# A change to a kernel

A Trainium2 kernel in raw Bass. Each change is traced through the code before it is run; then its result is given, and at the end why.

## The inputs

The reference program's inputs, by name, type and shape:

~~~text
x: float32 [8, 512, 256]
condB_zX: float32 [8]
condB_zY: float32 [8]
condB_zR: float32 [8]
itok_B_0_2: int32 [8]
L0_ffn_router_weight: float32 [256, 8]
L0_ffn_gate_up_proj: float32 [8, 256, 512]
L0_ffn_gate_up_proj_bias: float32 [8, 512]
L0_ffn_down_proj: float32 [8, 256, 256]
L0_ffn_down_proj_bias: float32 [8, 256]
L1_cond_W1: float32 [256, 64]
L1_cond_b1: float32 [64]
L1_cond_v: float32 [64]
L1_ffn_kernel: bfloat16 [256, 256]
L1_ffn_input_scale: float32 [1]
L1_ffn_kernel_scale: float32 [1]
L1_ffn_bias: bfloat16 [256]
~~~

## The kernel

This version passes the check below. Parts that the changes do not touch are left out, as marked.

~~~python
from contextlib import ExitStack
import concourse.bass as bass
from concourse import mybir
ALU = mybir.AluOpType
ACT = mybir.ActivationFunctionType
AX = mybir.AxisListType
F32 = mybir.dt.float32
F32R = mybir.dt.float32r
BF16 = mybir.dt.bfloat16
I32 = mybir.dt.int32
U32 = mybir.dt.uint32
P = 128
# ... lines 13 to 17 left out
def later(n, s, k, unroll, count):
    if isinstance(n, int) and n == count - 1:
        return None
    return n + 1, (s + 1) % unroll, k + (1 if s == unroll - 1 else 0)
def straight(count, unroll, step):
    for n in range(count):
        step(n, n % unroll, n // unroll)
def ds(i, n=1):
    return bass.ds(i, n)
def wait_count(eng, semaphore, count):
    if not isinstance(count, int) or count > 0:
        eng.wait_ge(semaphore, count)
def wait_alone(eng, semaphore, count, passed, passed_count):
    eng.wait_ge(passed, passed_count)
    eng.wait_ge(semaphore, count)
# ... lines 33 to 36 left out
def adaln_ffn_kernel(nc, x, zx, zy, zr, kinds, router_w, gate_up_w, gate_up_b, down_w, down_b,
                     w1, b1, v, ffn_k, in_scale, k_scale, ffn_b, out):
    B, S, H = x.shape
    E = router_w.shape[1]
    I = down_w.shape[1]
# ... lines 42 to 44 left out
    TB = S // P
    LAST_B, HALF = B - 1, S // P // 2
    NT = B * TB
    KH, KI = H // P, I // P
    assert B == E and H == I == F == 256 and TB == 4 and B % 2 == 0
    UNROLL = 8
    NB = (2 * B * S - E) // P + E
    T = B * S
    PAIR = 2
    PAIRED = (NB - 2) // 2 * 2
    steps = [[n, n + 1] for n in range(0, PAIRED, 2)] + [[n] for n in range(PAIRED, NB)]
    STEPS = len(steps)
    step_of = {n: g for g, blocks in enumerate(steps) for n in blocks}
    step_first = lambda g: steps[g][0] if 0 <= g < STEPS else (NB if g >= STEPS else 0)
    YR = 4
    FS = 4
# ... lines 61 to 66 stand in the diff
    assert QS == 4
    x_v = x.rearrange("b (t p) h -> b p t h", p=P)
    out_v = out.rearrange("b (t p) h -> b p t h", p=P)
    gate_up_v = gate_up_w.rearrange("e (k p) f -> e p k f", p=P)
    down_v = down_w.rearrange("e (k p) h -> e p k h", p=P)
    regions = nc.dram_tensor("regions", [E * CAP + P, W], F32).ap()
    y_rows = nc.dram_tensor("y_rows", [2 * T, H], F32).ap()
    y_v = y_rows.rearrange("(b t p c) h -> b p t c h", p=P, t=TB, c=2)
    with ExitStack() as ctx:
        def sem(name):
            return ctx.enter_context(nc.semaphore(name))
        def memory(scope):
            return lambda name, shape, dt=F32: scope.enter_context(nc.sbuf_tensor(name, shape, dt))
        gu_banks = ctx.enter_context(nc.psum_tensor("gu_banks", [P, 4, 512], F32))
        bank = [gu_banks[:, i] for i in range(4)] + [
            ctx.enter_context(nc.psum_tensor(f"bank{i}", [P, 512], F32)) for i in range(4, 8)]
        sb = memory(ctx)
        X = sb("X", [P, NT, H])
        tok_w = sb("tok_w", [P, 2, NT])
        ident = sb("ident", [P, P])
        with ExitStack() as ab:
# ... lines 88 to 90 left out
            dn_hi = sb("dn_hi", [P, E, KI, H], F32R)
            dn_lo = sb("dn_lo", [P, E, KI, H], F32R)
            gu_bias = sb("gu_bias", [P, E, GU])
            dn_bias = sb("dn_bias", [P, E, H], F32R)
            ones2 = sb("ones2", [P, P], F32R)
            block_expert = sb("block_expert", [1, NB], I32)
# ... lines 97 to 102 stand in the diff
                x_lo = sb("x_lo", [P, 2, TB, H + 2], F32R)
                uT = sb("uT", [P, KH, S])
                raw_db = sb("raw_db", [P, E * H // P])
                flat_db = sb("flat_db", [P, 2, E * H // P], F32R)
                diff_f = uT[:].rearrange("p k s -> p (k s)")[:, 0:5 * P].rearrange("p (m c) -> p m c", c=P)
                diff = sb("diff", [P, 6, P], F32R)
                above = sb("above", [P, P], BF16)
                ones_b = sb("ones_b", [P, P], BF16)
                zs = sb("zs", [P, 5, B])
# ... lines 112 to 114 left out
                best_i = sb("best_i", [P, TB, 8], U32)
# ... lines 116 to 119 left out
                pick = sb("pick", [P, 2, TB, E])
                placed = sb("placed", [P, 2, TB, E])
                follow = sb("follow", [P, E, TB + 1], BF16)
                chosen_by = sb("chosen_by", [P, 2, E, TB + 1], BF16)
                so_far = sb("so_far", [P, 2, E, TB + 1], BF16)
# ... lines 125 to 144 stand in the diff
                rows = sb("rows", [P, UNROLL, W])
                rowT_hi = sb("rowT_hi", [P, 2, PAIR * H], F32R)
                rowT_lo = sb("rowT_lo", [P, 2, PAIR * H], F32R)
                gu_sum = sb("gu_sum", [P, 2, PAIR * I])
                gate = sb("gate", [P, PAIR * I])
# ... lines 150 to 154 left out
                outs = sb("outs", [P, UNROLL, H])
                kind_row = sb("kind_row", [1, 4, B])
                kind_row_i = sb("kind_row_i", [1, 2, B], I32)
# ... lines 158 to 164 left out
                counts_i = sb("counts_i", [P, TB], I32)
                ones_f = sb("ones_f", [P, P])
                row_no = sb("row_no", [P, 2], I32)
                col_no = sb("col_no", [P, 2, R], I32)
# ... lines 169 to 181 left out
        sb = memory(ctx)
# ... lines 183 to 199 left out
        with ExitStack() as c1:
            sb = memory(c1)
            picks = sb("picks", [P, YR, TB, 2, H])
            xT = sb("xT", [P, 2, KH, S])
            hidden = sb("hidden", [A, 2, S])
        with ExitStack() as c2:
            sb = memory(c2)
            gaps_rhs = sb("gaps_rhs", [P, B, TB, P], F32R)
            probs = sb("probs", [P, S])
            probs_hi = sb("probs_hi", [P, 2, S], F32R)
            probs_lo = sb("probs_lo", [P, 2, S], F32R)
            fall = sb("fall", [P, S])
            falls = sb("falls", [P, 2, S], F32R)
# ... lines 213 to 220 left out
            quantT = sb("quantT", [P, KH, S], BF16)
# ... lines 222 to 234 left out
        lap_ready = sem("lap_ready")
        pair_psum = sem("pair_psum")
        pair_read = sem("pair_read")
        flow_step = sem("flow_step")
        u_ready = sem("u_ready")
        scattered = [sem(f"scattered{i}") for i in range(FS)]
# ... lines 241 to 252 left out
        bias_placed = sem("bias_placed")
        gu_bias_loaded = sem("gu_bias_loaded")
        sum_ready = sem("sum_ready")
        route_step = sem("route_step")
        so_far_ready = sem("so_far_ready")
# ... lines 258 to 264 stand in the diff
        odds_step = sem("odds_step")
        odds_ready = sem("odds_ready")
        experts_ready = sem("experts_ready")
        rows_loaded = [sem(f"rows_loaded{i}") for i in range(UNROLL)]
        rowT_psum = sem("rowT_psum")
        rowT_hi_ready = sem("rowT_hi_ready")
        rowT_lo_ready = sem("rowT_lo_ready")
# ... lines 272 to 281 left out
        outs_stored = [sem(f"outs_stored{i}") for i in range(UNROLL)]
# ... lines 283 to 347 left out
        result_stored = [sem(f"result_stored{i}") for i in range(2)]
        ZX, ZY, ZR, ZRN, SLOPE = range(5)
        lap = [bank[0], bank[1]]
        pair = [bank[2], bank[3]]
        SELF = 5
# ... lines 353 to 366 stand in the diff
        POOL_TABLES, DECAY_CLEAR = 9, 10
        score_bank = bank[6][:, 0:R]
        kind_bank = bank[7][:, 0:1]
        sums_bank = bank[3][:, H:H + 2 * TB].rearrange("p (t two) -> p t two", two=2)
        max_bank = bank[1][:, 0:R]
# ... lines 372 to 374 left out
        def _(sp):
            for i, z in enumerate((zx, zy, zr)):
                sp.dma_start(zs[:, i, :], z.partition_broadcast(P)).then_inc(z_loaded, 16)
            sp.dma_start(router_sb[:], router_w.rearrange("(k p) e -> p k e", p=P)).then_inc(router_loaded, 16)
            sp.dma_start(raw_db[:], down_b.rearrange("e (a f) -> (e a) f", a=P // E)).then_inc(bias_loaded, 16)
            def load_x(n):
                wait_count(sp, x_hi_ready, n - 3)
                sp.dma_start(X[:, n * TB:(n + 1) * TB, 0:H], x_v[n]).then_inc(x_loaded[n % 4], 16)
            def load_w(e):
                wait_count(sp, hi_ready, e - 3)
                sp.dma_start(gu_lo[:, e].bitcast(F32), gate_up_v[e]).then_inc(w_loaded[e % 4], 16)
                sp.dma_start(dn_lo[:, e].bitcast(F32), down_v[e]).then_inc(w_loaded[e % 4], 16)
# ... lines 387 to 392 left out
            sp.wait_ge(bias_step, 2)
            sp.wait_ge(bias_cleared, 1)
            for half in range(2):
                sp.dma_start(dn_bias[half:half + 1].bitcast(F32).rearrange("r e i -> r (e i)"),
                             flat_db[:, half, :].bitcast(F32)).then_inc(bias_placed, 16)
            sp.dma_start(gu_bias[:].rearrange("p e f -> p (e f)"),
                         gate_up_b.rearrange("e f -> (e f)").partition_broadcast(P)).then_inc(gu_bias_loaded, 16)
# ... lines 400 to 412 stand in the diff
                    sp.wait_ge(rowT_psum, step_of[n - UNROLL] + 1)
                    sp.wait_ge(dst_ready, n - UNROLL + 1)
# ... lines 415 to 421 stand in the diff
                             (scales[:, 1:2], k_scale.partition_broadcast(P)),
                             (bias_f[:], ffn_b.partition_broadcast(P))):
                sp.dma_start(dst, src).then_inc(c_loaded, 16)
            for dst, src in ((w1_sb[:], w1.rearrange("(k p) a -> p k a", p=P)),
# ... lines 426 to 432 stand in the diff
            def load_y(n):
                s = n % YR
                for h in range(2):
                    own = slice(h * HALF, (h + 1) * HALF)
                    if n >= YR:
                        sp.wait_ge((mix_step, mixed)[h], (3 * (n - YR) + 2, n - YR + 1)[h])
                    sp.dma_start(picks[:, s, own], y_v[n][:, own]).then_inc(y_loaded[h][s], 16)
            for n in range(B):
                load_y(n)
            for n in range(LAST_B):
                sp.wait_ge(mixed, n + 1)
                sp.dma_start(out_v[n], X[:, n * TB:(n + 1) * TB, 0:H]).then_inc(begun, 16)
            for h in range(2):
                own = slice(h * HALF, (h + 1) * HALF)
                sp.wait_ge(half_result, h + 1)
                sp.dma_start(out_v[LAST_B][:, own], X[:, LAST_B * TB:(LAST_B + 1) * TB, 0:H][:, own]).then_inc(half_stored, 16)
            sp.wait_ge(half_stored, 32)
        @block.gpsimd
        def _(pool):
            pool.memset(ident[:], 0.0).then_inc(pool_const, 1)
            pool.memset(diff_f, 0.0).then_inc(diff_step, 1)
            pool.memset(ones_b[:], 1.0).then_inc(pool_const, 1)
            pool.iota(column_i[:], [[1, E]], base=0, channel_multiplier=0).then_inc(pool_const, 1)
            pool.iota(token_i[:], [[2 * P, NT]], base=0, channel_multiplier=2).then_inc(pool_const, 1)
            pool.iota(blk_i[:], [[P, NB]], base=0, channel_multiplier=0).then_inc(pool_const, 1)
            pool.iota(base_i[:], [[CAP, E], [0, TB]], base=0, channel_multiplier=0).then_inc(pool_const, 1)
# ... lines 459 to 461 left out
            pool.affine_select(out=above[:], in_=ones_b[:], compare_op=ALU.is_gt, fill=0.0, base=0,
# ... lines 463 to 476 left out
            for n in range(B):
                pool.wait_ge(u_ready, n + 1)
                pool.wait_ge(slots_set, n + 1)
                for t in range(TB):
                    for c in range(2):
                        pool.indirect_dma_start(
                            out=regions, out_offset=bass.IndirectOffsetOnAxis(ap=slots[:, n, c, t:t + 1], axis=0),
                            in_=flow[:, n % FS, t, :], in_offset=None).then_inc(scattered[n % FS], 16)
            for m in range(NB):
                if m == 10:
# ... lines 487 to 492 left out
                    for i, (op, sign) in enumerate(((ALU.is_ge, 1), (ALU.is_ge, -1), (ALU.not_equal, 1))):
# ... lines 494 to 499 left out
                pool.indirect_dma_start(
                    out=y_rows, out_offset=bass.IndirectOffsetOnAxis(ap=slot_dst[:, m:m + 1], axis=0),
                    in_=outs[:, m % UNROLL, :], in_offset=None, bounds_check=2 * T - 1,
                    oob_is_err=False).then_inc(outs_stored[m % UNROLL], 16)
# ... lines 504 to 508 left out
            def spread_gaps(n):
                pool.tensor_tensor(gaps_rhs[:, n], max_rhs[:].bitcast(F32).unsqueeze(1).broadcast_to([P, TB, P]),
                                   spread[:, 0, n * TB:(n + 1) * TB].bitcast(F32).unsqueeze(2).broadcast_to([P, TB, P]),
                                   ALU.mult).then_inc(spread_ready, 1)
            def add_up(n):
                pool.wait_ge(ffn_sum_ready, n + 1)
                pool.wait_ge(begun, 16 * LAST_B)
                pool.dma_start(out_v[n], ffn_sum[:, n % 2], accum_op=ALU.add).then_inc(result_stored[n % 2], 16)
# ... lines 517 to 524 left out
        def _(a):
# ... lines 526 to 534 left out
            def x_rounded(n, s, k):
                a.wait_ge(x_loaded[n % 4], 16 * (n // 4 + 1))
                wait_count(a, lap_ready, 2 * (n - 1))
# ... lines 538 to 540 left out
            def flow_begun(n, s, k):
                wait_count(a, scattered[n % FS], 16 * 2 * TB * (n // FS))
                a.activation(flow[:, n % FS, :, TOKEN], token_f[:, n * TB:(n + 1) * TB], ACT.Copy)
                a.activation(flow[:, n % FS, :, 0:H], X[:, ds(n * TB, TB), 0:H], ACT.Identity, scale=zs[:, ZRN, ds(n)],
                             bias=zs[:, SLOPE, ds(n)]).then_inc(flow_ready, 1)
# ... lines 546 to 549 left out
            def transposed(n, s, k):
                wait_count(a, logits_psum, n)
                for half in range(KH):
                    a.wait_ge(uT_psum, 2 * n + half + 1)
                    a.activation(uT[:, half], uT_bank[half][:], ACT.Copy).then_inc(uT_ready, 1)
# ... lines 555 to 574 left out
            def finish_down(g):
                blocks = steps[g]
                a.wait_ge(down_psum, g + 1)
                for n in blocks:
                    wait_count(a, outs_stored[n % UNROLL], 16 * (n // UNROLL))
                first = blocks[0] % UNROLL
# ... lines 581 to 663 left out
            def pool_out_halves():
                a.wait_ge(norm_ready, LAST_B + 1)
                a.wait_ge(lifted, LAST_B)
                for h in range(2):
                    own = slice(h * HALF, (h + 1) * HALF)
# ... lines 669 to 673 left out
                    a.activation(scaled[:, own], pooled[:, own], ACT.Copy, scale=scales[:, 3:4]).then_inc(half_scaled, 1)
            def half_out(h):
                own = slice(h * HALF, (h + 1) * HALF)
                a.wait_ge(half_turned, h + 1)
                wait_count(a, ffn_psum, 2 * LAST_B)
                a.activation(quantT[:, :, h * HALF * P:(h + 1) * HALF * P],
                             bank[5 - 5 * h][:, 0:S // 2].bitcast(BF16).rearrange("p (k n) -> p k n", k=KH),
                             ACT.Copy).then_inc(half_quantT, 1)
                a.wait_ge(half_ffn, h + 1)
                a.activation(ffn[:, LAST_B % 2, own, :], bank[6 + h][:].rearrange("p (t f) -> p t f", f=F),
# ... lines 684 to 700 left out
        def _(pe):
            def step_a(n, s, k):
                pe.wait_ge(x_lo_ready, n + 1)
                wait_count(pe, pair_read, n)
                for g in range(2):
                    into = pair[g][:].rearrange("p (t h) -> p t h", h=H)
                    tiles = slice(2 * g, 2 * g + 2)
                    for half in (x_hi, x_lo):
# ... lines 709 to 716 stand in the diff
                for g in range(2):
                    own = ((FIRST, MIDDLE), (MIDDLE, LAST))[g]
                    both, one, into, source = ((AFTER, BEFORE, 1, 0), (BEFORE, AFTER, 0, 3))[g]
                    pe.matmul(lap[g][:], diff[:, both], x_hi[:, s, 1:3, 1:H + 1], start=True, stop=False)
                    for half in (x_hi, x_lo):
                        pe.matmul(lap[g][:, into * H:(into + 1) * H], diff[:, one], half[:, s, source, 1:H + 1],
                                  start=False, stop=False)
                        for t in range(2):
                            pe.matmul(lap[g][:, t * H:(t + 1) * H], diff[:, own[t]], half[:, s, 2 * g + t, 1:H + 1],
                                      start=False, stop=False)
                    mm = pe.matmul(lap[g][:], diff[:, both], x_lo[:, s, 1:3, 1:H + 1], start=False, stop=True)
# ... lines 728 to 733 stand in the diff
                for half in range(KH):
                    for t in range(TB):
                        mm = pe.transpose(uT_bank[half][:, t * P:(t + 1) * P],
                                          flow[:, n % FS, t, half * P:(half + 1) * P], ident[:])
                    mm.then_inc(uT_psum, 1)
            def route(n):
                wait_count(pe, slots_set, n - 1)
                pe.wait_ge(uT_ready, 2 * n + 2)
                for t in range(TB):
                    for half in range(KH):
                        mm = pe.matmul(logit_bank[n % 2][:, t, :], uT[:, half, t * P:(t + 1) * P], router_sb[:, half, :],
                                       start=(half == 0), stop=(half == KH - 1))
# ... lines 746 to 751 stand in the diff
            pe.wait_ge(pool_const, N_CONST_A)
# ... lines 753 to 763 stand in the diff
                wait_count(pe, rowT_lo_ready, g)
                for i, n in enumerate(steps[g]):
                    for half in range(KH):
                        mm = pe.transpose(bank[4][:, (i * KH + half) * P:(i * KH + half + 1) * P],
                                          rows[:, n % UNROLL, half * P:(half + 1) * P], ident[:])
                mm.then_inc(rowT_psum, 1)
            def split_product(acc, hi, lo, w_hi, w_lo, expert, parts, begun):
                for part in range(parts):
                    cols = slice(part * P, (part + 1) * P)
                    for left, right in ((hi, w_hi), (lo, w_hi), (hi, w_lo)):
                        mm = pe.matmul(acc, left[:, cols],
                                       right[:, ds(expert), part, :].rearrange("p e f -> p (e f)"),
# ... lines 776 to 779 left out
            def gate_up(g, i):
                d, own = g % 2, slice(i * H, (i + 1) * H)
                n = steps[g][i]
                if i == 0:
                    wait_count(pe, sum_ready, step_first(g - 1))
                    pe.wait_ge(rowT_lo_ready, g + 1)
                mm = split_product(gu_banks[:, 2 * d + i], rowT_hi[:, d, own], rowT_lo[:, d, own], gu_hi, gu_lo,
                                   experts[n], KH, False)
                mm.then_inc(gu_psum, 1)
            def next_experts(g):
                for m in steps[g]:
                    experts[m] = pe.value_load(block_expert[0:1, m:m + 1], min_val=0, max_val=E - 1)
            def act_transposed(g):
                pe.wait_ge(act_ready, g + 1)
                wait_count(pe, actT_lo_ready, g)
                for i in range(len(steps[g])):
                    for half in range(KI):
                        cols = slice((i * KI + half) * P, (i * KI + half + 1) * P)
                        mm = pe.transpose(bank[5][:, cols], act[:, cols], ident[:])
                mm.then_inc(actT_psum, 1)
            def down(g):
                pe.wait_ge(actT_lo_ready, g + 1)
                wait_count(pe, outs_ready, g - 1)
                for i, n in enumerate(steps[g]):
                    own, expert = slice(i * I, (i + 1) * I), experts.pop(n)
                    acc = bank[6 + g % 2][:, i * H:(i + 1) * H]
                    pe.matmul(acc, ones2[:], dn_bias[:, ds(expert), :].rearrange("r e h -> r (e h)"), start=True, stop=False)
                    mm = split_product(acc, actT_hi[:, own], actT_lo[:, own], dn_hi, dn_lo, expert, KI, True)
                mm.then_inc(down_psum, 1)
            pe.wait_ge(experts_ready, 1)
# ... lines 810 to 867 left out
            def exponents(n, kind):
# ... lines 869 to 871 left out
                pe.matmul(bank[0][:].rearrange("p (t n) -> p t n", n=P), ident_b[:],
                          masks[:, ds(kind), :].broadcast_to([P, TB, P]), start=False, stop=True).then_inc(gaps_psum, 1)
# ... lines 874 to 895 left out
            def pool_of(n):
                s = n % 2
                for j in range(TB):
# ... lines 899 to 901 left out
                    into, cols = bank[4 - j % 2][:, 0:H], slice(j * P, (j + 1) * P)
# ... lines 903 to 905 left out
                    pe.matmul(into, falls[:, s, cols], states[:, s, 0:H], start=False, stop=True).then_inc(pool_psum, 1)
# ... lines 907 to 965 left out
        def _(dve):
# ... lines 967 to 969 left out
            dve.tensor_scalar(zs[:, ZRN, :], zs[:, ZR, :], -1.0, None, ALU.mult).then_inc(z_step, 1)
            dve.scalar_tensor_tensor(out=zs[:, SLOPE, :], in0=zs[:, ZX, :], scalar=-2.0, in1=zs[:, ZR, :],
                                     op0=ALU.mult, op1=ALU.add).then_inc(z_step, 1)
            dve.memset(flow[:, :, :, CHOICE:W], 0.0).then_inc(z_step, 1)
            dve.memset(pad_row[:], 0.0).then_inc(z_step, 1)
# ... lines 975 to 979 left out
            dve.tensor_copy(blk_f[:], blk_i[:]).then_inc(z_step, 1)
# ... lines 981 to 983 left out
            dve.memset(pad_row[:, TOKEN:TOKEN + 1], NOWHERE)
            dve.memset(follow[:, :, 0:1], 0.0)
            dve.tensor_copy(base_b[0:1], base_i[0:1])
            dve.tensor_copy(base_f[:], base_i[:, :, 0]).then_inc(matrix_ready, 1)
# ... lines 988 to 995 left out
            dve.tensor_tensor(flat_db[:, 1, :], raw_db[:], flat_db[:, 0, :].bitcast(F32),
                              ALU.subtract).then_inc(bias_step, 1)
            def x_low(n):
                dve.wait_ge(x_hi_ready, n + 1)
                wait_count(dve, lap_ready, 2 * (n - 1))
                xn, hi, lo = X[:, n * TB:(n + 1) * TB, 0:H], x_hi[:, n % 2], x_lo[:, n % 2]
                dve.tensor_tensor(lo[:, :, 1:H + 1], xn, hi[:, :, 1:H + 1].bitcast(F32), ALU.subtract)
                dve.tensor_tensor(lo[:, :, 0:H + 2:H + 1], xn[:, :, 1:H - 1:H - 3], hi[:, :, 0:H + 2:H + 1].bitcast(F32),
                                  ALU.subtract).then_inc(x_lo_ready, 1)
            def step_a(n, s, k):
                u = flow[:, n % FS, :, 0:H]
                dve.wait_ge(flow_ready, n + 1)
# ... lines 1008 to 1034 stand in the diff
                dve.tensor_tensor(dn_lo[:, e], dn_lo[:, e].bitcast(F32), dn_hi[:, e].bitcast(F32),
                                  ALU.subtract).then_inc(w_split, 1)
            done = [0]
            def then(instruction):
                done[0] += 1
                instruction.then_inc(route_step, 1)
                dve.wait_ge(route_step, done[0])
            def best_two(n):
                dve.wait_ge(logits_psum, n + 1)
                dve.tensor_copy(logits[:], logit_bank[n % 2]).then_inc(logits_ready, 1)
                wait_alone(dve, logits_ready, n + 1, z_step, N_Z)
                for t in range(TB):
                    op = dve.max(best[:, t], logits[:, t])
                op.then_inc(best_step, 1)
                wait_alone(dve, best_step, n + 1, z_step, N_Z)
                for t in range(TB):
                    op = dve.max_index(best_i[:, t], best[:, t], logits[:, t])
                op.then_inc(index_step, 1)
                dve.wait_ge(index_step, n + 1)
                dve.tensor_copy(top[:, ds(n * TB, TB), :], best[:, :, 0:2]).then_inc(top_ready, 1)
                then(dve.tensor_copy(top_f[:], best_i[:, :, 0:2]))
                dve.tensor_copy(flow[:, n % FS, :, CHOICE], top_f[:, :, 0])
                then(dve.tensor_tensor(pick[:], expert_f[:].unsqueeze(1).unsqueeze(1).broadcast_to([P, 2, TB, E]),
                                       top_f[:].rearrange("p t c -> p c t").unsqueeze(3).broadcast_to([P, 2, TB, E]),
                                       ALU.is_equal))
                dve.wait_ge(carried, n + 1)
                then(dve.tensor_tensor(chosen_by[:, n % 2, :, 1:TB + 1].rearrange("p e t -> p t e"),
                                       pick[:, 0], pick[:, 1], ALU.add))
                dve.tensor_tensor_scan(so_far[:, n % 2].rearrange("p e t -> p (e t)"),
                                       follow[:].rearrange("p e t -> p (e t)"),
                                       chosen_by[:, n % 2].rearrange("p e t -> p (e t)"), 0.0, ALU.mult,
                                       ALU.add).then_inc(so_far_ready, 1)
                if n + 1 < B:
                    dve.wait_ge(so_far_ready, n + 1)
                    dve.tensor_copy(chosen_by[:, (n + 1) % 2, :, 0], so_far[:, n % 2, :, TB]).then_inc(carried, 1)
            def slots_of(n):
                dve.wait_ge(ranks_psum, n + 1)
                then(dve.tensor_tensor(placed[:], pick[:],
                                       rank_bank[n % 2].rearrange("p e t -> p t e").unsqueeze(1).broadcast_to([P, 2, TB, E]),
# ... lines 1074 to 1110 stand in the diff
            dve.tensor_tensor(tok_w[:, 1, :], odds[:, 1], tok_w[:, 0, :], ALU.mult).then_inc(odds_step, 1)
            def rows_low(g):
                cols = len(steps[g]) * H
                dve.wait_ge(rowT_hi_ready, g + 1)
                dve.tensor_tensor(rowT_lo[:, g % 2, 0:cols], bank[4][:, 0:cols],
                                  rowT_hi[:, g % 2, 0:cols].bitcast(F32), ALU.subtract).then_inc(rowT_lo_ready, 1)
                for n in steps[g]:
                    at = rows[:, n % UNROLL]
                    dve.scalar_tensor_tensor(out=slot_dst[:, n:n + 1], in0=at[:, CHOICE:CHOICE + 1],
                                             scalar=block_is[:, n:n + 1], in1=at[:, TOKEN:TOKEN + 1],
                                             op0=ALU.not_equal, op1=ALU.add).then_inc(dst_ready, 1)
            def biased(g, i):
                n = steps[g][i]
                expert = dve.value_load(block_expert[0:1, n:n + 1], min_val=0, max_val=E - 1)
                dve.wait_ge(gu_psum, n + 1)
                dve.tensor_tensor(gu_sum[:, :, i * I:(i + 1) * I].unsqueeze(1),
                                  gu_banks[:, 2 * (g % 2) + i].rearrange("p (o i two) -> p o two i", o=1, two=2),
                                  gu_bias[:, ds(expert), :].rearrange("p e (i two) -> p e two i", two=2),
                                  ALU.add).then_inc(sum_ready, 1)
# ... lines 1130 to 1135 left out
            def activated(g):
# ... lines 1137 to 1140 left out
                dve.scalar_tensor_tensor(out=act[:, 0:cols], in0=up[:, 0:cols], scalar=1.0, in1=gelu[:, 0:cols],
                                         op0=ALU.add, op1=ALU.mult).then_inc(act_ready, 1)
            def act_low(g):
                cols = len(steps[g]) * I
                dve.wait_ge(actT_hi_ready, g + 1)
                dve.tensor_tensor(actT_lo[:, 0:cols], bank[5][:, 0:cols], actT_hi[:, 0:cols].bitcast(F32),
                                  ALU.subtract).then_inc(actT_lo_ready, 1)
# ... lines 1148 to 1154 left out
            def tables_beside(n):
                if n == 20:
# ... lines 1157 to 1159 left out
                    table(dve.tensor_copy(kind_rep[:], kind_row[:, 0, :].unsqueeze(1).unsqueeze(3).broadcast_to([1, QS, B, TB])))
                    assert tdone[0] == KIND_STEPS
                if n == 22:
                    dve.tensor_scalar(kind_row[:, 1, :], kind_row[:, 0, :], 0.0, -2.0, ALU.is_equal, ALU.mult)
                    table(dve.tensor_scalar(kind_row[:, 2, :], kind_row[:, 0, :], 1.0, None, ALU.is_equal))
                    table(dve.tensor_tensor(kind_row[:, 1, :], kind_row[:, 1, :], kind_row[:, 2, :], ALU.subtract))
                if n == 24:
                    table(dve.tensor_scalar(kind_row_i[:, 1, :], kind_row[:, 1, :], 2.0, None, ALU.add))
                    table(dve.reciprocal(scales[:, 3:5], scales[:, 0:2]))
                    table(dve.tensor_tensor(scales[:, 2:3], scales[:, 0:1], scales[:, 1:2], ALU.mult))
# ... lines 1170 to 1253 left out
            def x_low(n):
                dve.wait_ge(X_hi_ready, n + 1)
                dve.tensor_tensor(X_lo[:, n * TB:(n + 1) * TB, 0:H], X[:, n * TB:(n + 1) * TB, 0:H],
                                  X_hi[:, n * TB:(n + 1) * TB, 0:H].bitcast(F32), ALU.subtract).then_inc(X_lo_ready, 1)
# ... lines 1258 to 1271 left out
            dve.tensor_scalar(own_max[:], ident[:, 0:R], from_left[:, P - 1:P], None, ALU.mult).then_inc(own_max_ready, 1)
# ... lines 1273 to 1281 left out
            dve.tensor_tensor(gap[:], score_col[:, 0], max_bank, ALU.subtract).then_inc(gap_col_ready, 1)
            dve.tensor_tensor(reach[:], max_bank, crossing[:], ALU.add).then_inc(reach_ready, 1)
            dve.wait_ge(reach_ready, 1)
            stat(dve.tensor_reduce(reach_max[:], reach[:], AX.X, ALU.max))
            dve.tensor_scalar(row_max[:], row_max[:], reach_max[:, 0:1], -1.0, ALU.max, ALU.mult).then_inc(max_ready, 1)
            dve.wait_ge(hi_set, 5)
            dve.wait_ge(max_ready, 1)
            dve.tensor_tensor(score_lhs[R:2 * R], score_row[R:2 * R], score_lhs[R:2 * R].bitcast(F32),
                              ALU.subtract).then_inc(lo_set, 1)
            dve.tensor_tensor(reach_lhs[R:2 * R], reach[R:2 * R].unsqueeze(1).broadcast_to([R, QS, R]),
                              reach_lhs[R:2 * R].bitcast(F32), ALU.subtract).then_inc(lo_set, 1)
            dve.tensor_tensor(max_rhs[3 * R:P], row_max[3 * R:P], max_rhs[3 * R:P].bitcast(F32),
                              ALU.subtract).then_inc(lo_set, 1)
            dve.tensor_tensor(diagonal(QS - 1), decay[:], diagonal(0).bitcast(F32), ALU.subtract).then_inc(lo_set, 1)
            def lows(n):
# ... lines 1297 to 1299 left out
                dve.tensor_tensor(probs_lo[:, s], probs[:], probs_hi[:, s].bitcast(F32),
                                  ALU.subtract).then_inc(probs_lo_ready, 1)
                dve.wait_ge(falls_ready, n + 1)
                dve.wait_ge(fall_ready, n + 1)
                dve.tensor_tensor(falls[R:2 * R, s], fall[R:2 * R], falls[R:2 * R, s].bitcast(F32),
                                  ALU.subtract).then_inc(falls_lo_ready, 1)
                dve.wait_ge(states_ready, n + 1)
                dve.tensor_tensor(states[2 * R:3 * R, s], bank[2][2 * R:3 * R, 0:H + 2],
                                  states[2 * R:3 * R, s].bitcast(F32), ALU.subtract).then_inc(states_lo_ready, 1)
            def norms(n):
# ... lines 1310 to 1314 left out
                dve.tensor_tensor(norm[:, n % 2], share[:], counts[:, ds(kind), :].rearrange("p k t -> p (k t)"),
                                  ALU.mult).then_inc(norm_ready, 1)
            def rounding(n):
# ... lines 1318 to 1323 left out
                dve.tensor_scalar(grid[:, s], grid[:, s], FP8_LEAST_NORMAL, FP8_GRID, ALU.max,
                                  ALU.mult).then_inc(grid_ready, 1)
                dve.wait_ge(grid_ready, n + 1)
                dve.tensor_tensor(lift[:], scaled[:], grid[:, s], ALU.add).then_inc(lifted, 1)
                dve.wait_ge(lifted, n + 1)
                wait_count(dve, quantT_psum, n - 1)
                dve.tensor_tensor(quant[:, s], lift[:], grid[:, s], ALU.subtract).then_inc(quant_ready, 1)
            def add_bias(n):
# ... lines 1332 to 1334 left out
                dve.tensor_tensor(ffn_sum[:, n % 2], ffn[:, n % 2], bias_f[:].unsqueeze(1).broadcast_to([P, TB, F]),
                                  ALU.add).then_inc(ffn_sum_ready, 1)
            def rounding_half(h):
                own, s = slice(h * HALF, (h + 1) * HALF), LAST_B % 2
# ... lines 1339 to 1344 left out
                dve.tensor_scalar(grid[:, s, own], grid[:, s, own], FP8_LEAST_NORMAL, FP8_GRID, ALU.max,
                                  ALU.mult).then_inc(half_round, 1)
                dve.wait_ge(half_round, 3 * h + 2)
                dve.tensor_tensor(lift[:, own], scaled[:, own], grid[:, s, own], ALU.add).then_inc(half_round, 1)
                dve.wait_ge(half_round, 3 * h + 3)
                dve.tensor_tensor(quant[:, s, own], lift[:, own], grid[:, s, own], ALU.subtract).then_inc(half_quant, 1)
            def result_half(h):
                own, s = slice(h * HALF, (h + 1) * HALF), LAST_B % 2
# ... lines 1353 to 1355 left out
                dve.tensor_tensor(ffn_sum[:, s, own], ffn[:, s, own], bias_f[:].unsqueeze(1).broadcast_to([P, HALF, F]),
                                  ALU.add).then_inc(half_sum, 1)
                dve.wait_ge(half_sum, h + 1)
                rows_of = X[:, LAST_B * TB + h * HALF:LAST_B * TB + (h + 1) * HALF, 0:H]
                dve.tensor_tensor(rows_of, rows_of, ffn_sum[:, s, own], ALU.add).then_inc(half_result, 1)
# ... lines 1361 to 1393 left out
~~~

## The check

Each version is built for the chip and then run in the instruction-level simulator with its race detector on. The run must end, and the outputs must be finite and agree with the reference within bounds. A version can fail by a data race, a semaphore race, a deadlock, NaN or inf, wrong values, a read of memory that it has not written, or a refusal by the build. The simulator fills memory that was never written with NaN and refuses most reads of bytes that still belong to an earlier tile.

## Change 1, to the kernel above

~~~diff
--- before.py
+++ after.py
@@ -61,6 +61,10 @@
     W = H + 16
     TOKEN, CHOICE = H, H + 1
     CAP = T + P
+    CUT = B - 2
+    FIRST_NB = (2 * CUT * S - E * (P - 1)) // P
+    LATE_NB = NB - FIRST_NB
+    assert FIRST_NB % 2 == 0
     NOWHERE = float(2 * 2 * T)
     R = B * TB
     QS = P // R
@@ -97,6 +101,9 @@
             block_row = sb("block_row", [1, NB], I32)
             block_is = sb("block_is", [P, NB])
             slot_dst = sb("slot_dst", [P, NB], U32)
+            slots = sb("slots", [P, B, 2, TB], U32)
+            pad_row = sb("pad_row", [P, W])
+            pads_at = sb("pads_at", [1, E], I32)
             with ExitStack() as a:
                 sb = memory(a)
                 x_hi = sb("x_hi", [P, 2, TB, H + 2], F32R)
@@ -125,20 +132,18 @@
                 base_i = sb("base_i", [P, E, TB], I32)
                 base_b = sb("base_b", [P, E, TB], BF16)
                 base_f = sb("base_f", [P, E])
-                slots = sb("slots", [P, B, 2, TB], U32)
                 slots_f = sb("slots_f", [P, 2, TB])
                 token_i = sb("token_i", [P, NT], I32)
                 token_f = sb("token_f", [P, NT])
-                pad_row = sb("pad_row", [P, W])
-                pads_at = sb("pads_at", [1, E], I32)
-                ends = sb("ends", [P, 5, E])
+                ends = sb("ends", [P, 10, E])
                 ends_i = sb("ends_i", [P, 2, E], I32)
                 column_i = sb("column_i", [P, E], I32)
                 odds = sb("odds", [P, 3, NT])
                 blk_i = sb("blk_i", [P, NB], I32)
                 blk_f = sb("blk_f", [P, NB])
-                blk_past = uT[:].rearrange("p k s -> p (k s)")[:, 0:NB * E].rearrange("p (n e) -> p n e", e=E)
-                blk_at = sb("blk_at", [P, NB])
+                blk_past = sb("blk_past", [P, FIRST_NB, E])
+                blk_at = sb("blk_at", [P, FIRST_NB])
+                above_b_tiles = sb("above_b_tiles", [P, 1536])
                 flow = sb("flow", [P, FS, TB, W])
             with ExitStack() as b_:
                 sb = memory(b_)
@@ -258,7 +263,6 @@
         carried = sem("carried")
         ranks_psum = sem("ranks_psum")
         slots_set = sem("slots_set")
-        totals_psum = sem("totals_psum")
         addresses_ready = sem("addresses_ready")
         pads_stored = sem("pads_stored")
         dst_ready = sem("dst_ready")
@@ -353,14 +357,13 @@
         uT_bank = [bank[4], bank[5]]
         logit_bank = [bank[6 + s][:, 0:TB * E].rearrange("p (t e) -> p t e", e=E) for s in range(2)]
         rank_bank = [bank[6 + s][:, 2 * TB * E:3 * TB * E].rearrange("p (e t) -> p e t", t=TB) for s in range(2)]
-        total_bank = bank[0][:, 0:E]
+        total_bank = [bank[6 + s][:, 3 * TB * E:3 * TB * E + E] for s in range(2)]
         W_DMAS, BIAS_DMAS, PLACE_DMAS = 2, 1, 2
         MIDDLE, FIRST, LAST, BEFORE, AFTER = range(5)
         N_CONST_A = 8
         DIFF_STEPS = 14
         N_Z = 11
         C_DMAS = 5
-        EARLY = 4
         at = lambda n: (n, n % UNROLL, n // UNROLL)
         stored = lambda s: 16 * len(range(s, NB, UNROLL))
         KIND_STEPS = 2
@@ -400,13 +403,11 @@
             sp.wait_ge(matrix_ready, 3)
             sp.dma_start(regions[E * CAP:E * CAP + P, :], pad_row[:]).then_inc(pads_stored, 16)
             sp.wait_ge(addresses_ready, 1)
-            for e in range(E):
-                at = sp.value_load(pads_at[0:1, e:e + 1], min_val=0, max_val=E * CAP - P)
-                sp.dma_start(regions[ds(at, P), :], pad_row[:]).then_inc(pads_stored, 16)
-            sp.wait_ge(addresses_ready, 2)
-            for s in range(FS):
-                sp.wait_ge(scattered[s], 16 * 2 * TB * (B // FS))
-            sp.wait_ge(pads_stored, 16 * (E + 1))
+            for n in range(CUT):
+                if n + FS >= CUT:
+                    sp.wait_ge(scattered[n % FS], 16 * 2 * TB * (n // FS + 1))
+            sp.wait_ge(pads_stored, 16)
+            sp.wait_ge(lap_ready, 2 * B)
             def load_rows(n):
                 row = sp.value_load(block_row[0:1, n:n + 1], min_val=0, max_val=E * CAP)
                 if n >= UNROLL:
@@ -415,7 +416,14 @@
                 sp.dma_start(rows[:, n % UNROLL, :], regions[ds(row, P), :]).then_inc(rows_loaded[n % UNROLL], 16)
             for n in range(UNROLL):
                 load_rows(n)
-            sp.wait_ge(rowT_lo_ready, 1)
+            sp.wait_ge(addresses_ready, 2)
+            for e in range(E):
+                at = sp.value_load(pads_at[0:1, e:e + 1], min_val=0, max_val=E * CAP - P)
+                sp.dma_start(regions[ds(at, P), :], pad_row[:]).then_inc(pads_stored, 16)
+            for n in range(UNROLL, 2 * UNROLL):
+                load_rows(n)
+            for s in range(FS):
+                sp.wait_ge(scattered[s], 16 * 2 * TB * (B // FS))
             for dst, src in ((kind_row_i[:, 0, :], kinds.rearrange("(o b) -> o b", o=1)),
                              (k_raw[:], ffn_k.rearrange("(k p) f -> p k f", p=P)),
                              (scales[:, 0:1], in_scale.partition_broadcast(P)),
@@ -426,7 +434,11 @@
                              (b1_sb[:], b1.rearrange("(a o) -> a o", o=1)),
                              (v_sb[:], v.rearrange("(a o) -> a o", o=1))):
                 sp.dma_start(dst, src).then_inc(w1_loaded, 16)
-            for n in range(UNROLL, NB):
+            for n in range(2 * UNROLL, FIRST_NB):
+                load_rows(n)
+            sp.wait_ge(pads_stored, 16 * (E + 1))
+            sp.wait_ge(addresses_ready, 3)
+            for n in range(FIRST_NB, NB):
                 load_rows(n)
             for s in range(UNROLL):
                 sp.wait_ge(outs_stored[s], stored(s))
@@ -709,8 +721,6 @@
                         pe.matmul(into, diff[:, SELF], half[:, s, tiles, 0:H], start=(half is x_hi), stop=False)
                         mm = pe.matmul(into, diff[:, SELF], half[:, s, tiles, 2:H + 2], start=False, stop=(half is x_lo))
                     mm.then_inc(pair_psum, 1)
-                if n >= 2:
-                    ranks(n - 2)
                 if n >= 1:
                     u_transposed(n - 1)
                 wait_count(pe, u_ready, n)
@@ -728,6 +738,7 @@
                     mm.then_inc(lap_ready, 1)
                 if n >= 1:
                     route(n - 1)
+                    ranks(n - 1)
             def u_transposed(n):
                 pe.wait_ge(u_ready, n + 1)
                 wait_count(pe, uT_ready, 2 * n)
@@ -746,6 +757,8 @@
                 mm.then_inc(logits_psum, 1)
             def ranks(n):
                 pe.wait_ge(so_far_ready, n + 1)
+                if n == CUT - 1 or n == B - 1:
+                    pe.matmul(total_bank[n % 2], ones_b[:], so_far[:, n % 2, :, TB], start=True, stop=True)
                 pe.matmul(rank_bank[n % 2], above[:], chosen_by[:, n % 2, :, 1:TB + 1], start=True, stop=False)
                 pe.matmul(rank_bank[n % 2], ones_b[:], so_far[:, n % 2, :, 0:TB], start=False, stop=False)
                 pe.matmul(rank_bank[n % 2], ones_b[:], base_b[:], start=False, stop=True).then_inc(ranks_psum, 1)
@@ -753,11 +766,9 @@
             pe.wait_ge(matrix_ready, 3)
             pe.wait_ge(router_loaded, 16)
             straight(B, 2, step_a)
-            ranks(B - 2)
             u_transposed(B - 1)
             route(B - 1)
             ranks(B - 1)
-            pe.matmul(total_bank, ones_b[:], so_far[:, (B - 1) % 2, :, TB], start=True, stop=True).then_inc(totals_psum, 1)
             def rows_transposed(g):
                 for i, n in enumerate(steps[g]):
                     pe.wait_ge(rows_loaded[n % UNROLL], 16 * (n // UNROLL + 1))
@@ -1008,27 +1019,21 @@
                 dve.tensor_tensor(u, u, X[:, ds(n * TB, TB), 0:H], ALU.mult).then_inc(flow_step, 1)
                 if n + 1 < B:
                     x_low(n + 1)
-                if n >= 2:
-                    slots_of(n - 2)
+                if n >= 1:
+                    split(n - 1)
+                    best_two(n - 1)
                 dve.wait_ge(pair_psum, 2 * n + 2)
-                dve.wait_ge(flow_step, 2 * n + 1)
-                for g in range(2):
-                    ug = u[:, 2 * g:2 * g + 2, :]
-                    op = dve.scalar_tensor_tensor(out=ug, in0=pair[g][:].rearrange("p (t h) -> p t h", h=H),
-                                                  scalar=zs[:, ZX, ds(n)], in1=ug, op0=ALU.mult, op1=ALU.add)
-                    op.then_inc(flow_step if g == 0 else pair_read, 1)
-                dve.wait_ge(flow_step, 2 * n + 2)
+                dve.wait_ge(flow_step, n + 1)
+                dve.scalar_tensor_tensor(out=u, in0=gu_banks[:, 2:4].rearrange("p g (t h) -> p (g t) h", h=H),
+                                         scalar=zs[:, ZX, ds(n)], in1=u, op0=ALU.mult, op1=ALU.add).then_inc(pair_read, 1)
+                if n >= 1:
+                    slots_of(n - 1)
                 dve.wait_ge(pair_read, n + 1)
                 dve.wait_ge(lap_ready, 2 * n + 2)
-                for g in range(2):
-                    ug = u[:, 2 * g:2 * g + 2, :]
-                    op = dve.scalar_tensor_tensor(out=ug, in0=lap[g][:].rearrange("p (t h) -> p t h", h=H),
-                                                  scalar=zs[:, ZY, ds(n)], in1=ug, op0=ALU.mult, op1=ALU.add)
-                op.then_inc(u_ready, 1)
-                if n >= 1:
-                    best_two(n - 1)
-                if n < EARLY:
-                    split(n)
+                dve.scalar_tensor_tensor(out=u, in0=gu_banks[:, 0:2].rearrange("p g (t h) -> p (g t) h", h=H),
+                                         scalar=zs[:, ZY, ds(n)], in1=u, op0=ALU.mult, op1=ALU.add).then_inc(u_ready, 1)
+                if n == CUT:
+                    first_blocks()
             def split(e):
                 dve.wait_ge(hi_ready, e + 1)
                 dve.tensor_tensor(gu_lo[:, e], gu_lo[:, e].bitcast(F32), gu_hi[:, e].bitcast(F32), ALU.subtract)
@@ -1074,37 +1079,57 @@
                                        ALU.mult))
                 then(dve.tensor_reduce(slots_f[:], placed[:], AX.X, ALU.add))
                 dve.tensor_copy(slots[:, n], slots_f[:]).then_inc(slots_set, 1)
+            COUNT, PADDED, END, ONE, JUMP, FULL, TAKEN, AT, ROOM, BIG = range(10)
+            ends_of = lambda i: ends[:, i, :]
+            def rounded_down(plus, into):
+                then(dve.tensor_scalar(ends_i[:, 0, :], ends_of(COUNT), float(plus), None, ALU.add))
+                then(dve.tensor_scalar(ends_i[:, 1, :], ends_i[:, 0, :], 7, 7, ALU.logical_shift_right,
+                                       ALU.logical_shift_left))
+                then(dve.tensor_copy(ends_of(into), ends_i[:, 1, :]))
+            def blocks_from(first, count):
+                own = slice(first, first + count)
+                then(dve.tensor_tensor_scan(ends_of(END), ends_of(ONE), ends_of(PADDED), 0.0, ALU.mult, ALU.add))
+                then(dve.tensor_tensor(blk_past[:, 0:count], blk_f[:, 0:count].unsqueeze(2).broadcast_to([P, count, E]),
+                                       ends_of(END).unsqueeze(1).broadcast_to([P, count, E]), ALU.is_ge))
+                then(dve.tensor_reduce(blk_at[:, 0:count], blk_past[:, 0:count], AX.X, ALU.add))
+                then(dve.tensor_scalar(block_is[:, own], blk_at[:, 0:count], float(E - 1), None, ALU.min))
+                dve.tensor_copy(block_expert[:, own], block_is[0:1, own]).then_inc(experts_ready, 1)
+                then(dve.tensor_tensor(blk_past[:, 0:count], blk_past[:, 0:count],
+                                       ends_of(JUMP).unsqueeze(1).broadcast_to([P, count, E]), ALU.mult))
+                then(dve.tensor_reduce(blk_at[:, 0:count], blk_past[:, 0:count], AX.X, ALU.add))
+                then(dve.tensor_tensor(blk_at[:, 0:count], blk_at[:, 0:count], blk_f[:, 0:count], ALU.add))
+            def first_blocks():
+                dve.memset(ends_of(ONE), 1.0)
+                dve.wait_ge(ranks_psum, CUT)
+                then(dve.tensor_copy(ends_of(COUNT), total_bank[(CUT - 1) % 2]))
+                rounded_down(0, FULL)
+                dve.tensor_copy(ends_of(PADDED), ends_of(FULL))
+                then(dve.tensor_scalar(ends_of(JUMP), ends_of(FULL), -1.0, float(CAP), ALU.mult, ALU.add))
+                blocks_from(0, FIRST_NB)
+                dve.tensor_copy(block_row[:, 0:FIRST_NB], blk_at[0:1]).then_inc(addresses_ready, 1)
+                then(dve.tensor_tensor(ends_of(ROOM), ends_of(FULL), ends_of(END), ALU.subtract))
+                then(dve.tensor_scalar(ends_of(ROOM), ends_of(ROOM), float(FIRST_NB * P), 0.0, ALU.add, ALU.max))
+                then(dve.tensor_tensor(ends_of(TAKEN), ends_of(ROOM), ends_of(FULL), ALU.min))
+            def late_blocks():
+                dve.wait_ge(ranks_psum, B)
+                then(dve.tensor_copy(ends_of(COUNT), total_bank[(B - 1) % 2]))
+                dve.tensor_tensor(pads_at[:], ends[0:1, COUNT], base_f[0:1], ALU.add).then_inc(addresses_ready, 1)
+                rounded_down(P - 1, FULL)
+                then(dve.tensor_tensor(ends_of(PADDED), ends_of(FULL), ends_of(TAKEN), ALU.subtract))
+                dve.memset(ends[:, JUMP, E - 1:E], float(E * CAP))
+                then(dve.tensor_tensor(ends[:, JUMP, 0:E - 1], ends[:, TAKEN, 1:E], ends[:, FULL, 0:E - 1], ALU.subtract))
+                then(dve.tensor_scalar(ends[:, JUMP, 0:E - 1], ends[:, JUMP, 0:E - 1], float(CAP), None, ALU.add))
+                blocks_from(FIRST_NB, LATE_NB)
+                dve.tensor_scalar(block_row[:, FIRST_NB:NB], blk_at[0:1, 0:LATE_NB], ends[0:1, TAKEN, 0:1], float(E * CAP),
+                                  ALU.add, ALU.min).then_inc(addresses_ready, 1)
             x_low(0)
             straight(B, 2, step_a)
-            slots_of(B - 2)
+            split(B - 1)
             best_two(B - 1)
-            split(EARLY)
             slots_of(B - 1)
-            COUNT, PADDED, END, ONE, JUMP = range(5)
-            ends_of = lambda i: ends[:, i, :]
-            dve.memset(ends_of(ONE), 1.0)
-            dve.wait_ge(totals_psum, 1)
-            then(dve.tensor_copy(ends_of(COUNT), total_bank))
-            dve.tensor_tensor(pads_at[:], ends[0:1, COUNT], base_f[0:1], ALU.add).then_inc(addresses_ready, 1)
-            then(dve.tensor_scalar(ends_i[:, 0, :], ends_of(COUNT), float(P - 1), None, ALU.add))
-            then(dve.tensor_scalar(ends_i[:, 1, :], ends_i[:, 0, :], 7, 7, ALU.logical_shift_right,
-                                   ALU.logical_shift_left))
-            then(dve.tensor_copy(ends_of(PADDED), ends_i[:, 1, :]))
-            dve.tensor_scalar(ends_of(JUMP), ends_of(PADDED), -1.0, float(CAP), ALU.mult, ALU.add)
-            then(dve.tensor_tensor_scan(ends_of(END), ends_of(ONE), ends_of(PADDED), 0.0, ALU.mult, ALU.add))
-            then(dve.tensor_tensor(blk_past, blk_f[:].unsqueeze(2).broadcast_to([P, NB, E]),
-                                   ends_of(END).unsqueeze(1).broadcast_to([P, NB, E]), ALU.is_ge))
-            then(dve.tensor_reduce(blk_at[:], blk_past, AX.X, ALU.add))
-            then(dve.tensor_scalar(block_is[:], blk_at[:], float(E - 1), None, ALU.min))
-            dve.tensor_copy(block_expert[:], block_is[0:1]).then_inc(experts_ready, 1)
-            then(dve.tensor_tensor(blk_past, blk_past, ends_of(JUMP).unsqueeze(1).broadcast_to([P, NB, E]), ALU.mult))
-            then(dve.tensor_reduce(blk_at[:], blk_past, AX.X, ALU.add))
-            then(dve.tensor_tensor(blk_at[:], blk_at[:], blk_f[:], ALU.add))
-            dve.tensor_scalar(block_row[:], blk_at[0:1], float(E * CAP), None, ALU.min).then_inc(addresses_ready, 1)
             dve.wait_ge(top_ready, B)
             dve.tensor_tensor(odds[:, 0], top[:, :, 1], top[:, :, 0], ALU.subtract).then_inc(odds_step, 1)
-            for e in range(EARLY + 1, E):
-                split(e)
+            late_blocks()
             dve.wait_ge(odds_ready, 1)
             then(dve.tensor_scalar(odds[:, 2], odds[:, 1], 1.0, None, ALU.add))
             then(dve.reciprocal(tok_w[:, 0, :], odds[:, 2]))
~~~

### Trace

1. Hunks in order.
   - Constants `CUT`, `FIRST_NB`, `LATE_NB`.
   - `slots`, `pad_row`, `pads_at` leave scope `a`.
   - `ends` grows to 10 rows; `blk_past` becomes its own tile; `above_b_tiles` goes in front of `flow`.
   - `totals_psum` and `EARLY` go; `total_bank` moves to banks 6 and 7.
   - SP loads 8 row blocks before all scatters are done, then the pads, 8 more blocks, the scatter wait, constants, blocks up to `FIRST_NB`, the pads wait and the rest.
   - PE: `ranks(n - 1)` follows `route(n - 1)`; the total matmul runs twice.
   - DVE: `step_a` is reordered with two-bank operands; the block tables come in two parts.

2. Numbers. `QS = P // R` with `QS == 4` gives R=32, so B=E=8, T=4096, CAP=4224, NB=71. CUT=6, FIRST_NB=(6144-1016)//128=40 (even), LATE_NB=31. Full blocks after six batches number at least (6144-8·127)/128=40.06, so 40 always exist. Total ceilings are at most 71, so 31 late blocks suffice.

3. Do PE and DVE block each other? Trip n=1: PE does pair(1), u_transposed(0) after `u_ready`≥1, lap(1), route(0), then ranks(0) waits `so_far_ready`≥1. DVE does x_low(2), split(0), best_two(0) on `logits_psum`≥1 from route(0), raising so_far. It then reads pair(1), and slots_of(0) waits `ranks_psum`≥1. PE reaches step 2 with x_lo_ready=3 already raised, waits `pair_read`≥2, which DVE raises before slots_of(0), then waits `u_ready`≥2 for u_transposed(1). Trip n=7 has the same shape: route(6) needs `slots_set`≥5, set in DVE step 5. No cycle is visible. ACT's step order and the place of its weight rounding are left out; split(n-1) asks for `hi_ready`≥n in step n, one less than the old split(n).

4. Counters. `flow_step` now rises once per n, matching `dve.wait_ge(flow_step, n + 1)`. `pair_read` and `u_ready` still rise once per n. `addresses_ready` rises in first_blocks, at pads_at and at the late rows: 1, 2, 3, matching SP's three waits. Split covers e=0..6 in steps 1..7 and 7 afterwards.

5. Two-bank operands: `gu_banks[:, 2:4]` with "p g (t h) -> p (g t) h" merges strides 512 and 256 into a [128,4,256] view, matching u. The Trainium skill allows one instruction to read several PSUM banks. Both halves are complete through `pair_psum`≥2n+2 and `lap_ready`≥2n+2, and PE's next writes wait for `pair_read` and `u_ready`.

6. Can the total be damaged? It uses columns 96..103 of bank 7 (n=5 and n=7 are odd). It is one `start=True, stop=True` matmul issued before the rank group; the rank's start clears bits, not data, as the skill's PSUM page states. While first_blocks reads bank 7, PE can reach route(6), which is bank 6, then ranks(6), which waits for `so_far_ready`≥7 from DVE step 7. For the last total, bank 7 is next written by a down step, which needs DVE's later work. No bank conflict.

7. Bank parity in the tighter loop: route(n+1) reuses the bank of n-1 and waits `slots_set`≥n, so slots_of(n-1) has read it. ranks(n-1) follows DVE's logits read through `so_far_ready`. Ordered.

8. Scatter waits on SP: n=2,3 give slots 2,3 ≥128; n=4,5 give slots 0,1 ≥256. Could batch 6 fill slot 2's count? flow_begun(6) already waits for 128 there, so its DMAs start after that value. One set of increments meets each wait.

9. Early `rows` writes alias scope `a`. rows is 8·272·4=8704 bytes, covering x_hi (8256) and the head of x_lo. The last readers are lap matmuls, and `sp.wait_ge(lap_ready, 2 * B)` precedes load_rows(0). That closes the overlap.

10. Do other b_ tiles strike `flow` while batches 6 and 7 are being scattered? rows, rowT_hi, rowT_lo, gu_sum, gate take 23040 bytes; five unseen lines, taken as 2048 each, give outs at 33280..41472. The printed tiles before flow total about 35.1 KB plus seven unseen small ones, say 35.7 KB. So outs can overlap flow slots 0 and 1 (up to about 44.4 KB), last used by batches 4 and 5, whose scatters SP awaited before load_rows(0). Slots 2 and 3 lie above outs. The constant DMAs follow the full scatter wait. Pool's table writes at `m == 10` are left out, with their addresses and waits.

11. Space. Printed persistent and ab tiles, with gu_hi and gu_lo at 32768 each, come to about 159440 bytes. Scope a adds about 52456, giving 211896, plus about 40 of rounding and seven small unseen tiles. The limit is about 208 KiB (224 KiB less 16), leaving a few hundred bytes at most. It is tight but appears to fit; the unseen lines decide.

12. First addresses: JUMP=CAP-FULL gives row = e·CAP + 128n - END(e-1), correct. TAKEN=min(max(5120-(END-FULL),0),FULL) sums to 5120. Late: the JUMP sum for e is eCAP-ΣFULL+TAKEN(1..e), and the scalar TAKEN_0 completes it to TAKEN(0..e). Past all experts the minimum gives E·CAP, the pad block. Values agree.

13. RAW on DVE: dependent steps go through `then`; the unawaited PADDED copy and JUMP memset are followed by a completed `then` on the FIFO engine before they are read.

14. Is late `block_expert` read too soon, since PE waits only `experts_ready`≥1? rows_transposed(1) needs `rowT_lo_ready`≥1, raised after late_blocks in DVE order, far before step 20. Blocks 40 and up are also loaded after `addresses_ready`≥3. DVE's own value_load follows awaited `then` calls.

15. Regions: blocks 0..39 hold rows of batches 0..5 only; batches 6 and 7 and the pads write higher rows, so concurrent DMAs touch disjoint addresses. Pads sit beyond the final counts, and blocks from 40 wait for `16 * (E + 1)`. slots, pad_row and pads_at now lie outside the reused scope.

16. Weighing: no printed line shows a fault. The riskiest new access is the early rows load over x_hi/x_lo, closed by the lap_ready wait. Residual risks are space and Pool's unseen tables over flow slots 2 and 3. The forecast is a pass.

Verdict before the run: it passes the check (chance of passing: 75 in 100).

### Result

The version passed the check. It also gave the right result on a Trainium2 chip.

## Why change 1 passed

A near version failed with a data race:

~~~text
PsumBankConflict: PSUM bank conflict (core 0): DVE READ(bank7) and the earlier PE WRITE(bank7) both use PSUM bank 7, partitions 0-31, and nothing orders them: the earlier instruction is PE instruction #283 and engine DVE is only synchronized with PE instructions through #282.
Prior Instruction I-3251 :  PE Matmult out=[dt.float32@bank7_set+96:[[512, 128], [1, 8]]] in=[dt.bfloat16@so_far_set+44:[[80, 128], [5, 8]], dt.bfloat16@ones_b_set:[[128, 128], [1, 128]]] start_tensor_calc=True stop_tensor_calc=True tile_size=(128, 128) tile_position=(0, 0)  update:S[totals_psum]++1
[cut]
~~~

From that version to this one:

~~~diff
--- before.py
+++ after.py
@@ -264,5 +264,4 @@
         ranks_psum = sem("ranks_psum")
         slots_set = sem("slots_set")
-        totals_psum = sem("totals_psum")
         addresses_ready = sem("addresses_ready")
         pads_stored = sem("pads_stored")
@@ -409,4 +408,5 @@
                     sp.wait_ge(scattered[n % FS], 16 * 2 * TB * (n // FS + 1))
             sp.wait_ge(pads_stored, 16)
+            sp.wait_ge(lap_ready, 2 * B)
             def load_rows(n):
                 row = sp.value_load(block_row[0:1, n:n + 1], min_val=0, max_val=E * CAP)
@@ -758,10 +758,9 @@
             def ranks(n):
                 pe.wait_ge(so_far_ready, n + 1)
+                if n == CUT - 1 or n == B - 1:
+                    pe.matmul(total_bank[n % 2], ones_b[:], so_far[:, n % 2, :, TB], start=True, stop=True)
                 pe.matmul(rank_bank[n % 2], above[:], chosen_by[:, n % 2, :, 1:TB + 1], start=True, stop=False)
                 pe.matmul(rank_bank[n % 2], ones_b[:], so_far[:, n % 2, :, 0:TB], start=False, stop=False)
                 pe.matmul(rank_bank[n % 2], ones_b[:], base_b[:], start=False, stop=True).then_inc(ranks_psum, 1)
-                if n == CUT - 1 or n == B - 1:
-                    pe.matmul(total_bank[n % 2], ones_b[:], so_far[:, n % 2, :, TB], start=True,
-                              stop=True).then_inc(totals_psum, 1)
             pe.wait_ge(pool_const, N_CONST_A)
             pe.wait_ge(matrix_ready, 3)
@@ -1102,5 +1101,5 @@
             def first_blocks():
                 dve.memset(ends_of(ONE), 1.0)
-                dve.wait_ge(totals_psum, 1)
+                dve.wait_ge(ranks_psum, CUT)
                 then(dve.tensor_copy(ends_of(COUNT), total_bank[(CUT - 1) % 2]))
                 rounded_down(0, FULL)
@@ -1113,5 +1112,5 @@
                 then(dve.tensor_tensor(ends_of(TAKEN), ends_of(ROOM), ends_of(FULL), ALU.min))
             def late_blocks():
-                dve.wait_ge(totals_psum, 2)
+                dve.wait_ge(ranks_psum, B)
                 then(dve.tensor_copy(ends_of(COUNT), total_bank[(B - 1) % 2]))
                 dve.tensor_tensor(pads_at[:], ends[0:1, COUNT], base_f[0:1], ALU.add).then_inc(addresses_ready, 1)
~~~

The easiest place to break was PSUM bank 7. `total_bank[n % 2]` now shares it with the odd batches' ranks, and VectorE reads those ranks as soon as `ranks_psum` rises.

The line that keeps it right is `pe.matmul(total_bank[n % 2], ones_b[:], so_far[:, n % 2, :, TB], start=True, stop=True)`, placed ahead of the three rank matmuls. Only the last of those carries `then_inc(ranks_psum, 1)`. The Trainium skill's TensorE page says matmuls complete in program order, so that increment also covers the total. `first_blocks` and `late_blocks` can then wait on `ranks_psum`.

The near version issued the total after the increment, with `totals_psum` of its own. Its message names PE instruction #283, the matmul at `bank7_set+96` that updates `totals_psum`, and says DVE was synchronized only through #282. #282 is likely the last rank matmul, and the read is likely `placed` in `slots_of`, which needs only `ranks_psum`; the DVE instruction is not printed.

The columns are disjoint, but the deciding rule, in the message and the skill's PSUM page, goes by bank and quadrant. The total's `start` comes before the rank group opens, and the rank group's own `start` clears bits, not data.

The trace in hindsight. The forecast was right. Step 6 decided it: "issued before the rank group" is the order that the near version lacked. It did not spell out that the `ranks_psum` increment therefore covers the total, and step 16 ranked the early `rows` load as riskier.

Recounted: `NB` 71, `FIRST_NB` 40, 159440 bytes of persistent and `ab` tiles (with the left-out `gu_hi` and `gu_lo` taken as 32768 each) and 52456 for the printed tiles of scope `a`, 211896 together.

Steps 10 and 11 rested on left-out tiles (five taken as 2048 bytes, and seven small ones), and step 3 on left-out ScalarE code. The result settles that the build found space and that the run ended. The chip's right result agrees, but the placement of the unseen tiles and Pool's left-out table writes remain unprinted.

To carry over. When a matmul is added to a PSUM bank that another engine reads on an existing semaphore, check that it is issued before the matmul carrying that increment, or that a wait orders it and the read, even if its columns are disjoint from those read.
